# A change to a kernel

A Trainium2 kernel in raw Bass. Each change is traced through the code before it is run; then its result is given, and at the end why.

## The inputs

From the reference program:

~~~python
kernel_name = 'mk_prb_d2_jaxref_r8_89f004'
~~~

The reference program's inputs, by name, type and shape:

~~~text
L0_attn_x: float32 [2, 1024, 128]
L0_attn_bv_q: float32 [16, 8]
L0_attn_bv_k: float32 [16, 8]
L0_attn_bv_v: float32 [16, 8]
L0_ffn_gw: float32 [128, 32]
L0_ffn_gb: float32 [32]
L0_ffn_w1: float32 [32, 128, 64]
L0_ffn_b1: float32 [32, 64]
L0_ffn_w3: float32 [32, 128, 64]
L0_ffn_b3: float32 [32, 64]
L0_ffn_w2: float32 [32, 64, 128]
L0_ffn_b2: float32 [32, 128]
L0_ffn_sw1: float32 [128, 128]
L0_ffn_sb1: float32 [128]
L0_ffn_sw3: float32 [128, 128]
L0_ffn_sb3: float32 [128]
L0_ffn_sw2: float32 [128, 128]
L0_ffn_sb2: float32 [128]
L1_attn_pos_emb_k: float32 [256, 8]
L1_attn_Wq: float32 [128, 128]
L1_attn_Wk: float32 [128, 128]
L1_attn_Wv: float32 [128, 128]
L1_attn_Wproj: float32 [128, 128]
L1_ffn_gate_w: float32 [16, 128]
L1_ffn_gate_bias: float32 [16]
L1_ffn_gate_proj: float32 [16, 176, 128]
L1_ffn_up_proj: float32 [16, 176, 128]
L1_ffn_down_proj: float32 [16, 128, 176]
L1_ffn_shared_gate_w: float32 [352, 128]
L1_ffn_shared_up_w: float32 [352, 128]
L1_ffn_shared_down_w: float32 [128, 352]
~~~

## The kernel

This version passes the check below. Parts that the changes do not touch are left out, as marked.

~~~python
from contextlib import ExitStack
import concourse.bass as bass
from concourse import mybir
F32 = mybir.dt.float32
F32R = mybir.dt.float32r
BF16 = mybir.dt.bfloat16
U32 = mybir.dt.uint32
ALU = mybir.AluOpType
ACT = mybir.ActivationFunctionType
AX = mybir.AxisListType
P = 128
B, T, D = 2, 1024, 128
N = B * T
NT = N // P
H, HD = 16, 8
NB = T // P
CH = 512
NC = N // CH
EPS = 1e-5
TERMS = 3
RADIUS = 128
BAND = 3 * P
RELROW = 4 * P
# ... lines 24 to 27 left out
        self.index, self.E, self.per_group, self.top_groups = index, experts, group, top_groups
        self.G = experts // group
        self.rows = rows
# ... lines 31 to 35 left out
def view(ap, *free):
    return bass.AP(ap.tensor, ap.offset, [ap.ap[0], *[list(f) for f in free]])
def f32(ap):
    return ap.bitcast(F32)
# ... lines 40 to 42 left out
class Router:
    def __init__(self, nc, ctx, layer):
        def tile(name, shape, dt=F32):
            return ctx.enter_context(nc.sbuf_tensor(f"r{layer.index}_{name}", shape, dt))
        def sem(name):
            return ctx.enter_context(nc.semaphore(f"r{layer.index}_{name}"))
        self.layer = layer
        E, G = layer.E, layer.G
        self.sc, self.masked = tile("sc", [P, NT, E]), tile("masked", [P, NT, E])
        self.pair, self.gs = tile("pair", [P, 6, NT * G]), tile("gs", [P, NT, G])
# ... lines 53 to 59 left out
def choose(router, sb, dve, then, chosen):
    layer, k = router.layer, router.layer.index
    E, G, PG = layer.E, layer.G, layer.per_group
    sc, masked, pair, gs, cmp_a, cmp_b = router.sc, router.masked, router.pair, router.gs, router.cmp_a, router.cmp_b
# ... lines 64 to 81 left out
    one, other = view(gs[:], [G, NT], [1, G], [0, G]), view(gs[:], [G, NT], [0, G], [1, G])
# ... lines 83 to 110 left out
        ins = dve.max(top[:, t, :], masked[:, t, :])
# ... lines 112 to 114 left out
        ins = dve.max_index(topi[:, t, :], top[:, t, :], masked[:, t, :])
# ... lines 116 to 143 left out
        ins = pe.transpose(banks[t // 4][0:E + 1, (t % 4) * P:(t % 4 + 1) * P], router.cw[:, t, :], sb["const"][:, C_ID:C_ID + P])
# ... lines 145 to 160 left out
def prepare(nc, d, sb, scr, router):
    layer = router.layer
    k = layer.index
    with ExitStack() as ctx:
        def tile(name, shape, dt=F32):
            return ctx.enter_context(nc.sbuf_tensor(f"{name}_{k}", shape, dt))
        def sem(name):
            return ctx.enter_context(nc.semaphore(f"{name}_{k}"))
        E, G, PG = layer.E, layer.G, layer.per_group
# ... lines 170 to 174 left out
        bank = [ctx.enter_context(nc.psum_tensor(f"bank{i}_{k}", [P, CH], F32)) for i in range(8)]
# ... lines 176 to 180 left out
            ecol = tile("ecol", [P, 2])
# ... lines 182 to 184 left out
        loaded, x_loaded = sem("loaded"), sem("x_loaded")
        var_ready, rstd_ready, xn_ready = sem("var_ready"), sem("rstd_ready"), sem("xn_ready")
        turned, hi_ready, lo_ready = sem("turned"), sem("hi_ready"), sem("lo_ready")
        gw_ready, logits_ready, exp_in, exp_ready = sem("gw_ready"), sem("logits_ready"), sem("exp_in"), sem("exp_ready")
        step, stored, att_ready = sem("step"), sem("stored"), sem("att_ready")
        back, x_ready, w_ready, proj_ready, proj_hi, proj_used = (sem("back"), sem("x_ready"), sem("w_ready"),
                                                        sem("proj_ready"), sem("proj_hi"), sem("proj_used"))
        ident = sb["const"][:, C_ID:C_ID + P]
# ... lines 193 to 375 left out
def sigmoid_attention(nc, d, sb, scr, router):
    SCALE = 4.0 * HD ** -0.5
    HALF, QUARTER = T // 2, T // 4
    PAIRS = B * H // 2
    with ExitStack() as ctx:
        def tile(name, shape, dt=F32):
            return ctx.enter_context(nc.sbuf_tensor("a0_" + name, shape, dt))
        def sem(name):
            return ctx.enter_context(nc.semaphore("a0_" + name))
        qs = tile("q", [P, 2, HALF], F32R)
        ks = tile("k", [P, 2, T], F32R)
        vs = tile("v", [P, 2, NB, 32])
        probs = tile("probs", [P, 4, T])
        ys = tile("y", [P, 2, QUARTER])
        st = [ctx.enter_context(nc.psum_tensor(f"a0_st{i}", [P, T], F32)) for i in range(2)]
        acc = [ctx.enter_context(nc.psum_tensor(f"a0_acc{i}", [P, CH], F32)) for i in range(2)]
        qk_loaded = [sem(f"qk_loaded{s}") for s in range(2)]
        y_stored = [sem(f"y_stored{s}") for s in range(2)]
        cleared, v_ready, st_ready, masked = sem("cleared"), sem("v_ready"), sem("st_ready"), sem("masked")
        passed = sem("passed")
        sig_done = sem("sig_done")
        probs_used = sem("probs_used")
        y_saved = sem("y_saved")
        step = sem("step")
        banks = [st[c // 2][:, c % 2 * CH:(c % 2 + 1) * CH] for c in range(NC)]
        block = ctx.enter_context(nc.Block())
        @block.sync
        def _(sp):
            def load(n, s):
                for g in range(2):
                    rows = slice(64 * g, 64 * g + TERMS * HD)
                    sp.dma_start(f32(qs[rows, s, :]), scr["q0h"][:, bass.ds(n, 1), :, g * HALF:(g + 1) * HALF]
                                 .rearrange("w a r t -> w (a r) t")).then_inc(qk_loaded[s], 16)
                    sp.dma_start(f32(ks[rows, s, :]), scr["k0h"][:, bass.ds(n, 1)]
                                 .rearrange("w a r t -> w (a r) t")).then_inc(qk_loaded[s], 16)
# ... lines 411 to 429 left out
        def _(pool):
# ... lines 431 to 433 left out
            def mask(i, t):
                j = t % NB
                pool.wait_ge(sig_done, 16 * i + t + 3)
                part = probs[:, j % 4, j * P:(j + 1) * P]
# ... lines 438 to 453 left out
        def _(pe):
            def scores(i, t):
                s, j = t // NB % 2, t % NB
                if j == 0:
                    pe.wait_ge(qk_loaded[s], 64 * i + 64 * (t // (2 * NB)) + 64)
                pe.wait_ge(sig_done, 16 * i + t + 1)
                for g in range(2):
                    lo = max(j * P - g * HALF, 0)
                    if lo < HALF:
                        rows = slice(64 * g, 64 * g + TERMS * HD)
                        ins = pe.matmul(st[j % 2][:, g * HALF + lo:(g + 1) * HALF], ks[rows, s, j * P:(j + 1) * P],
                                        qs[rows, s, lo:HALF], start=True, stop=True)
                ins.then_inc(st_ready, 1)
            def values(i, t):
                s, j = t // NB, t % NB
                if j == 0:
                    pe.wait_ge(v_ready, 2 * i + s + 1)
                    pe.wait_ge(y_saved, 2 * i + s + 1)
                pe.wait_ge(masked, 16 * i + t + 1)
                for r in range(4):
                    lo = max(j * P - r * QUARTER, 0)
                    if lo < QUARTER:
                        ins = pe.matmul(acc[s][32 * r:32 * r + 32, lo:QUARTER], vs[:, s, j, :],
                                        probs[:, j % 4, r * QUARTER + lo:(r + 1) * QUARTER],
                                        start=(j == 0), stop=(j == 2 * r + 1))
                ins.then_inc(probs_used, 1)
# ... lines 480 to 489 left out
            pe.wait_ge(sig_done, 8 * B * H + 2)
            weights_turned(router, sb, pe, banks)
        @block.scalar
        def _(act):
            act.sem_inc(sig_done, 2)
            with act.Fori(0, PAIRS // 4) as i:
                for t in range(8 * NB):
                    j = t % NB
                    act.wait_ge(st_ready, 64 * i + t + 1)
                    act.wait_ge(probs_used, 64 * i + t + 1)
                    act.activation(probs[:, j % 4, j * P:], st[j % 2][:, j * P:], ACT.Sigmoid, scale=SCALE).then_inc(sig_done, 1)
            weights_hi(router, sb, act, banks)
        @block.vector
        def _(dve):
            count = [0]
            def then(ins):
                count[0] += 1
                ins.then_inc(step, 1)
                dve.wait_ge(step, count[0])
            dve.sem_inc(y_saved, 2)
            dve.sem_inc(probs_used, 4)
            for s in range(2):
                dve.sem_inc(y_stored[s], 16)
            for _ in choose(router, sb, dve, then, router.sc):
                pass
            with dve.Fori(0, PAIRS) as i:
                for s in range(2):
                    dve.wait_ge(probs_used, 16 * i + 8 * s + 8 + 4)
                    dve.wait_ge(y_stored[s], 64 * i + 16)
                    dve.tensor_copy(ys[:, s, :], acc[s][:, 0:QUARTER]).then_inc(y_saved, 1)
            weights_lo(router, sb, dve, banks)
# ... lines 521 to 810 stand in the diff
def experts(nc, d, sb, scr, layer):
    k = layer.index
    E, CK = layer.E, layer.chunks
    K = len(CK)
    R = layer.rows
    with ExitStack() as ctx:
        def tile(name, shape, dt=F32):
            return ctx.enter_context(nc.sbuf_tensor(f"f{k}_{name}", shape, dt))
        def sem(name):
            return ctx.enter_context(nc.semaphore(f"f{k}_{name}"))
# ... lines 821 to 831 left out
        gate = tile("gate", [P, 2, CH]); up = tile("up", [P, 2, CH]); hid = tile("hid", [P, 2, CH])
        hid_hi = tile("hid_hi", [P, 4, CH], F32R); hid_lo = tile("hid_lo", [P, 4, CH], F32R)
        if k == 1:
            yv, ysum = sb["xn"], sb["v"]
            y_hi, y_lo = tile("y_hi", [P, N], F32R), tile("y_lo", [P, N], F32R)
            wp = tile("wp", [P, D]); wp_hi = tile("wp_hi", [P, D], F32R); wp_lo = tile("wp_lo", [P, D], F32R)
        else:
            yv = tile("yv", [P, N])
        yT = sb["yT"]
        def pb(name):
            return ctx.enter_context(nc.psum_tensor(f"f{k}_{name}", [P, CH], F32))
        g_ps, u_ps, c_ps = [pb(f"g{i}") for i in range(2)], [pb(f"u{i}") for i in range(2)], [pb(f"c{i}") for i in range(2)]
# ... lines 844 to 850 stand in the diff
        y_ready, turned, out_ready, out_stored = sem("y_ready"), sem("turned"), sem("out_ready"), sem("out_stored")
        names = [("w1", 0), ("w3", 1), ("w2", 2), ("sel", 3)]
        block = ctx.enter_context(nc.Block())
        def pieces(m, c0, c1):
            if m != 2:
                return [(P, c0 * P, min(c1 * P, R))]
            full = R // P
# ... lines 858 to 860 left out
        def _(sp):
            if k == 0:
                sp.dma_start(b1[:], d["b1"]).then_inc(small, 16)
                sp.dma_start(b3[:], d["b3"]).then_inc(small, 16)
                sp.dma_start(b2[0:E + 1, :], d["b2"]).then_inc(small, 16)
                sp.dma_start(b2[LO_ROW:LO_ROW + E + 1, :], d["b2"]).then_inc(small, 16)
                sp.dma_start(yv[:].rearrange("p (b t) -> p b t", b=B), scr["y0"]).then_inc(att_loaded, 16)
            else:
                sp.dma_start(wp[:], d["wproj"]).then_inc(small, 16)
            def load(n):
                c0, c1 = groups[n]
                s = n % 2
                if n >= 2:
                    sp.wait_ge(raw_lo, n - 1)
                for name, m in names:
                    for rows, a, b in pieces(m, c0, c1):
                        dst = raw[0:rows, s, m, a - c0 * P:b - c0 * P]
                        if m == 2:
                            sp.dma_start(dst.rearrange("p (c n) -> p c n", n=D),
                                         d[f"w2_{k}"][a:a + (b - a) // P * rows].rearrange("(c p) n -> p c n", p=rows)).then_inc(raw_loaded[s], 16)
                        else:
                            sp.dma_start(dst, d[f"{name}_{k}"][:, a:b]).then_inc(raw_loaded[s], 16)
# ... lines 883 to 892 stand in the diff
                load(n)
            if k == 1:
                for t in range(NC):
                    sp.wait_ge(out_ready, t + 1)
                    sp.dma_start(d["out"].rearrange("(c t p) d -> c p t d", p=P, t=4)[t], sb["x"][:, 4 * t:4 * t + 4, :]).then_inc(out_stored, 16)
                sp.wait_ge(out_stored, 16 * NC)
        def raw_count(n):
            return sum(len(pieces(m, *groups[g])) for g in range(n % 2, n + 1, 2) for m in range(4))
        def split_hi(eng, n, copy):
            c0, c1 = groups[n]
            eng.wait_ge(raw_loaded[n % 2], 16 * raw_count(n))
            for m in range(4):
                for rows, a, b in pieces(m, c0, c1):
                    ins = copy((*w_hi, sel)[m][0:rows, a:b], raw[0:rows, n % 2, m, a - c0 * P:b - c0 * P])
            ins.then_inc(raw_hi, 1)
        def split_lo(eng, n):
            c0, c1 = groups[n]
            eng.wait_ge(raw_hi, n + 1)
# ... lines 911 to 916 left out
        def _(pe):
# ... lines 918 to 970 left out
        def _(act):
# ... lines 972 to 999 left out
        def _(pool):
# ... lines 1001 to 1013 left out
        def _(dve):
            count = [0]
# ... lines 1016 to 1034 left out
            with dve.Fori(0, NC) as ti:
# ... lines 1036 to 1041 left out
                for c in range(K):
# ... lines 1043 to 1054 left out
                    if k == 1 and K - 6 <= c < K - 2:
                        at = c - (K - 6)
                        if at == 0:
                            dve.wait_ge(att_loaded, 32)
                        else:
                            dve.wait_ge(quotient_step, ti * 3 + at)
                        quotient[at]().then_inc(quotient_step if at < 3 else att_ready, 1)
# ... lines 1062 to 1066 left out
            if k == 1:
                for c in range(NC):
                    dve.wait_ge(turned, c + 1)
                    part = sb["x"][:, 4 * c:4 * c + 4, :]
                    bank = (z_ps, g_ps[0])[c % 2]
                    dve.tensor_tensor(part, bank[:].rearrange("p (t d) -> p t d", d=D), part, ALU.add).then_inc(out_ready, 1)
def two_layers(nc, d):
    with ExitStack() as ctx:
        def tile(name, shape, dt=F32):
            return ctx.enter_context(nc.sbuf_tensor(name, shape, dt))
        sb = {
            "const": tile("const", [P, C_ALL]),
            "x": tile("x", [P, NT, D]), "xn": tile("xn", [P, NT, D]),
            "x_hi": tile("x_hi", [P, N], F32R), "x_lo": tile("x_lo", [P, N], F32R),
            "v": tile("v", [P, N]),
            "cw_split": tile("cw_split", [P, N], F32R),
            "yT": tile("yT", [P, N]),
        }
        scr = {}
        for name in ("q0", "k0", "q1", "ka", "kb"):
            whole = nc.dram_tensor("scr_" + name, (TERMS, B, P, T), F32, kind="Internal").ap()
            scr[name] = whole.rearrange("w b p t -> w p b t")
            scr[name + "h"] = whole.rearrange("w b (h r) t -> w (b h) r t", r=HD)
# ... lines 1090 to 1102 stand in the diff
            sigmoid_attention(nc, d, sb, scr, router)
        experts(nc, d, sb, scr, L0)
        with ExitStack() as stage:
            router = Router(nc, stage, L1)
            prepare(nc, d, sb, scr, router)
            softmax_attention(nc, d, sb, scr, router)
        experts(nc, d, sb, scr, L1)
def selection(layer, np):
    sel = np.zeros((P, layer.rows), np.float32)
    per = 64 if layer.index == 0 else 176
    for r in range(layer.rows):
# ... lines 1114 to 1125 left out
def laid_out(inputs, np):
# ... lines 1127 to 1133 left out
    out = {
# ... lines 1135 to 1152 left out
        "ecol": np.stack([np.tile(pos[RADIUS], H), np.tile(pos[RADIUS - 1], H)], 1),
        "emb": np.tile(by_offset, (TERMS, 1)),
# ... lines 1155 to 1170 left out
~~~

## The check

Each version is built for the chip and then run in the instruction-level simulator with its race detector on. The run must end, and the outputs must be finite and agree with the reference within bounds. A version can fail by a data race, a semaphore race, a deadlock, NaN or inf, wrong values, a read of memory that it has not written, or a refusal by the build. The simulator fills memory that was never written with NaN and refuses most reads of bytes that still belong to an earlier tile. The race detector takes semaphore waits and drains, with what follows from them, as order. Queue order serves between TensorE's matmuls and transposes, except in the row-tile case below; on another engine it does not order a compute instruction's write after an earlier compute instruction's read, whatever the distance. It also counts as data races, when nothing orders them, two engines on one PSUM bank and 32-partition quadrant, reads included; two matmuls from different row tiles of one tiling mode into one bank and quadrant; and two Pool instructions in which different Q7 cores both read or both write the same 16 partitions, the cores being counted from each operand's start partition. A wait on an engine's compute instruction covers its earlier compute instructions. Most reads of SBUF or PSUM bytes last written under another tensor's name are refused, padding included.

## Change 1, to the kernel above

~~~diff
--- before.py
+++ after.py
@@ -521,290 +521,318 @@
 def softmax_attention(nc, d, sb, scr, router):
     SCALE = HD ** -0.5
     K3 = TERMS * HD
-    MROW = 32
-    LEAD = 6
-    BLOCKS = B * H * NB
-    RD = 16
+    MROW = K3
+    PAIRS = B * H // 2
+    HALF, QUARTER = T // 2, T // 4
+    SLOTS = 16 * PAIRS
+    LS = 14
+    LR = LS + 8
+    RING = 16
     with ExitStack() as ctx:
         def tile(name, shape, dt=F32):
             return ctx.enter_context(nc.sbuf_tensor("a1_" + name, shape, dt))
         def sem(name):
             return ctx.enter_context(nc.semaphore("a1_" + name))
         qs = tile("q", [P, 2, T], F32R)
-        ks = [tile(n, [P, 2, T // 2], F32R) for n in ("ka", "kb")]
-        vs = tile("v", [P, 2, NB, 32])
-        probs = tile("probs", [P, 8, T])
-        rel_sb = tile("rel", [P, 4, BAND]); rel_raw = tile("rel_raw", [P, 4, BAND])
-        rel_part = [tile(f"rel_part{n}", [P, 8, BAND], BF16) for n in range(3)]
-        rel_rest = tile("rel_rest", [P, 4, BAND])
-        negmax = tile("negmax", [P, 4]); ys = tile("y", [P, 2, P])
-        ident_b = tile("ident_b", [P, P], BF16)
-        emb = tile("emb", [K3, 3, BAND]); emb_hi = tile("emb_hi", [K3, BAND], F32R); emb_all = tile("emb_all", [K3, BAND], F32R)
-        ecol = tile("ecol", [K3, 4]); zeros = tile("zeros", [P, P])
-        s_ps = ctx.enter_context(nc.psum_tensor("a1_s_ps", [P, T], F32))
+        ka, kb = tile("ka", [P, 2, T], F32R), tile("kb", [P, 2, T], F32R)
+        vs = tile("v", [P, 2, 2, NB, 32])
+        probs = tile("probs", [P, 4, T])
+        rel_sb = tile("rel", [P, 4, 2, BAND])
+        rel_raw = tile("rel_raw", [P, RING, 2, BAND])
+        part = tile("part", [P, 2, 2, 2, 4])
+        negmax = tile("negmax", [P, 2, 2, 4])
+        rows_sb = tile("rows", [8, 2, P], F32R)
+        ys = tile("y", [P, 2, QUARTER])
+        ident_r = tile("ident_r", [P, P], F32R)
+        emb = tile("emb", [P, 3, BAND]); emb_hi = tile("emb_hi", [P, BAND], F32R); emb_all = tile("emb_all", [P, BAND], F32R)
+        ecol = tile("ecol", [P, 4]); zeros = tile("zeros", [P, P])
+        duo = [ctx.enter_context(nc.psum_tensor(f"a1_duo{i}", [P, T], F32)) for i in range(3)]
         rel_ps = ctx.enter_context(nc.psum_tensor("a1_rel_ps", [P, CH], F32))
         acc = ctx.enter_context(nc.psum_tensor("a1_acc_ps", [P, CH], F32))
-        st = [ctx.enter_context(nc.psum_tensor(f"a1_st_ps{i}", [P, T], F32)) for i in range(2)]
         ident = sb["const"][:, C_ID:C_ID + P]
-        max_row = rel_ps[0:1, BAND:BAND + P]
-        loaded, cleared, step, emb_ready, zeroed = sem("loaded"), sem("cleared"), sem("step"), sem("emb_ready"), sem("zeroed")
-        q_loaded = [sem(f"q_loaded{s}") for s in range(2)]
-        k_loaded = [sem(f"k_loaded{s}") for s in range(2)]
+        max_rows = rel_ps[0:8, BAND:BAND + P]
+        loaded, cleared, step, emb_ready, zeroed, ones_ready = (sem("loaded"), sem("cleared"), sem("step"), sem("emb_ready"),
+                                                                sem("zeroed"), sem("ones_ready"))
+        guarded = sem("guarded")
+        qk_loaded = [sem(f"qk_loaded{s}") for s in range(4)]
         rel_written = [sem(f"rel_written{s}") for s in range(4)]
         rel_read = [sem(f"rel_read{s}") for s in range(4)]
+        row_stored = [sem(f"row_stored{s}") for s in range(2)]
         y_stored = [sem(f"y_stored{s}") for s in range(2)]
-        rel_ready, rel_saved, hi_ready, lo_ready = sem("rel_ready"), sem("rel_saved"), sem("hi_ready"), sem("lo_ready")
-        s_ready, max_ready, row_ready, row_saved = sem("s_ready"), sem("max_ready"), sem("row_ready"), sem("row_saved")
-        st_ready, v_ready = sem("st_ready"), sem("v_ready")
-        passed = sem("passed")
-        rest_ready, mid_ready = sem("rest_ready"), sem("mid_ready")
-        exp_done = sem("exp_done")
-        pv_done = sem("pv_done")
-        y_saved = sem("y_saved")
+        rel_ready, saved_act, saved_dve = sem("rel_ready"), sem("saved_act"), sem("saved_dve")
+        s_ready, part_ready, max_ready, row_ready, row_saved = (sem("s_ready"), sem("part_ready"), sem("max_ready"),
+                                                                sem("row_ready"), sem("row_saved"))
+        st_ready, exp_done, v_ready, pv_done, y_saved = sem("st_ready"), sem("exp_done"), sem("v_ready"), sem("pv_done"), sem("y_saved")
         def wait(eng, s, value):
-            if not isinstance(value, int) or value > 0:
+            if value > 0:
                 eng.wait_ge(s, value)
-        def pipeline(eng, one):
-            for k in range(-LEAD, 4):
-                one(0, k)
-            with eng.Fori(0, BLOCKS // 16 - 1) as i:
-                for k in range(4, 20):
-                    one(i, k)
-            for k in range(BLOCKS - 12, BLOCKS + 4):
-                one(0, k)
-        def there(k, lead=0):
-            return 0 <= k + lead < BLOCKS
-        def slot(k):
-            return k // NB % 2
-        banks = [st[c // 2][:, c % 2 * CH:(c % 2 + 1) * CH] for c in range(NC)]
+        def rows(pair, hd, count):
+            g = 2 * (pair % 2) + hd
+            return slice(32 * g, 32 * g + count)
+        def home(pair):
+            return pair // 2 % 2
+        def on_act(r):
+            return r % 4 != 3
+        def saved_before(r):
+            return sum(on_act(x) for x in range(r)), sum(not on_act(x) for x in range(r))
+        slots = range(-LR, SLOTS + 4)
+        job_of = {}
+        for n in slots:
+            if 0 <= n + LS < SLOTS:
+                job_of["s", n + LS] = len(job_of)
+            if 0 <= n < SLOTS:
+                job_of["t", n] = len(job_of)
+        at_job = {v: k for k, v in job_of.items()}
+        def bank_pair(kind, index):
+            return duo[job_of[kind, index] % 3]
+        banks = [duo[c // 2][:, c % 2 * CH:(c % 2 + 1) * CH] for c in range(NC)]
         block = ctx.enter_context(nc.Block())
         @block.sync
         def _(sp):
-            sp.dma_start(emb[:, 0, :], d["emb"]).then_inc(loaded, 16)
-            sp.dma_start(ecol[:], d["ecol24"]).then_inc(loaded, 16)
             sp.wait_ge(zeroed, 1)
-            sp.dma_start(scr["rel"][:, :, 0:P - 1].rearrange("s p u -> p s u"), view(zeros[:], [0, RD], [1, P - 1])).then_inc(loaded, 16)
-            sp.wait_ge(loaded, 48)
-            sp.wait_ge(cleared, 4)
-            def load(name, dst, n, s, loaded):
-                for g in range(2):
-                    src = scr[name][:, bass.ds(n, 1)]
-                    if name != "q1h":
-                        src = src[:, :, :, g * (T // 2):(g + 1) * (T // 2)]
-                    sp.dma_start(f32(dst[64 * g:64 * g + K3, s, :]), src.rearrange("w a r t -> w (a r) t")).then_inc(loaded[s], 16)
-            def one(i, k):
-                if k == -LEAD:
-                    load("q1h", qs, 0, 0, q_loaded)
-                    load("kah", ks[0], 0, 0, k_loaded)
-                    load("kbh", ks[1], 0, 0, k_loaded)
-                if there(k, 5):
-                    x = k + 5
-                    sp.wait_ge(rel_written[x % 4], 64 * i + 16 * (x // 4) + 16)
-                    sp.sem_inc(passed, 1)
-                    wait(sp, lo_ready, 16 * i + x - 3)
-                    sp.sem_inc(passed, 1)
-                    row = scr["rel"][x % RD]
-                    skewed = bass.AP(row.tensor, row.offset + P - 1, [[RELROW - 1, P], [1, BAND]])
-                    sp.dma_start(rel_raw[:, x % 4, :], skewed).then_inc(rel_read[x % 4], 16)
-                if there(k, 6):
-                    x = k + 6
-                    sp.wait_ge(rel_saved, 16 * i + x + 1)
-                    sp.sem_inc(passed, 1)
-                    sp.dma_start(scr["rel"][x % RD, :, P - 1:P - 1 + BAND], rel_sb[:, x % 4, :]).then_inc(rel_written[x % 4], 16)
-                if k >= 0 and k - k % NB + NB < BLOCKS and k % NB < 3:
-                    first = k - k % NB
-                    if k == first:
-                        wait(sp, st_ready, 16 * i + k)
-                        sp.sem_inc(passed, 1)
-                    name, dst, loaded_ = (("q1h", qs, q_loaded), ("kah", ks[0], k_loaded), ("kbh", ks[1], k_loaded))[k % NB]
-                    load(name, dst, 2 * i + k // NB + 1, slot(k + NB), loaded_)
-                if k >= 4 and k % 4 == 3:
-                    batch = k // 4 - 1
-                    sp.wait_ge(y_saved, 4 * i + batch + 2)
-                    sp.sem_inc(passed, 1)
-                    for q in range(4):
-                        tile_i = batch % 2 * 4 + q
-                        sp.dma_start(scr["y1s"][bass.ds(2 * i + batch // 2, 1), :, tile_i * P:(tile_i + 1) * P].rearrange("a r n -> (a r) n"),
-                                     ys[32 * q:32 * q + 2 * HD, batch % 2, :]).then_inc(y_stored[batch % 2], 16)
-            pipeline(sp, one)
+            for g in range(4):
+                sp.dma_start(emb[32 * g:32 * g + K3, 0, :], d["emb"]).then_inc(loaded, 16)
+                sp.dma_start(ecol[32 * g:32 * g + K3, :], d["ecol24"]).then_inc(loaded, 16)
+            sp.wait_ge(cleared, 1)
+            sp.dma_start(scr["rel"][:, :, :, 0:P - 1].rearrange("s h p u -> p (s h) u"),
+                         view(zeros[:], [0, 2 * RING], [1, P - 1])).then_inc(guarded, 16)
+            sp.wait_ge(ones_ready, 2)
+            def load(pair):
+                for hd in range(2):
+                    to = rows(pair, hd, K3)
+                    for name, dst in (("q1h", qs), ("kah", ka), ("kbh", kb)):
+                        sp.dma_start(f32(dst[to, home(pair), :]), scr[name][:, 2 * pair + hd]).then_inc(qk_loaded[pair % 4], 16)
+            for n in slots:
+                if n == -LR:
+                    for pair in range(4):
+                        load(pair)
+                if n >= 8 and n % 16 == 0 and n // 16 + 3 < PAIRS:
+                    pair = n // 16 + 3
+                    sp.wait_ge(st_ready, 16 * (pair - 4) + 16)
+                    load(pair)
+                r = n + LR - 1
+                if r % 2 == 1 and r < SLOTS:
+                    e = r // 2
+                    act_n, dve_n = saved_before(r + 1)
+                    wait(sp, saved_act, act_n)
+                    wait(sp, saved_dve, dve_n)
+                    if e >= RING:
+                        sp.wait_ge(rel_read[e % 4], 16 * ((e - RING) // 4 + 1))
+                    if e == 0:
+                        sp.wait_ge(guarded, 16)
+                    sp.dma_start(scr["rel"][e % RING, :, :, P - 1:P - 1 + BAND].rearrange("h p u -> p h u"),
+                                 rel_sb[:, e % 4, :, :]).then_inc(rel_written[e % 4], 16)
+                r = n + LR - 3
+                if r > 0 and r % 2 == 1 and r < SLOTS:
+                    e = r // 2
+                    sp.wait_ge(rel_written[e % 4], 16 * (e // 4 + 1))
+                    wait(sp, rel_read[e % 4], 16 * (e // 4))
+                    if e >= RING:
+                        pair, j = (e - RING) // NB, (e - RING) % NB
+                        sp.wait_ge(st_ready, 16 * pair + j // 4 * 8 + min(j + 1, NB - 1) + 1)
+                    row = scr["rel"][e % RING]
+                    skewed = bass.AP(row.tensor, row.offset + P - 1, [[RELROW - 1, P], [P * RELROW, 2], [1, BAND]])
+                    sp.dma_start(rel_raw[:, e % RING, :, :], skewed).then_inc(rel_read[e % 4], 16)
+                m = n + LS - 3
+                if m % 8 == 7 and 0 <= m < SLOTS:
+                    h = m // 8
+                    pair, x = h // 2, h % 2
+                    sp.wait_ge(row_saved, h + 1)
+                    for hd in range(2):
+                        to = 32 * (2 * (pair % 2) + hd) + MROW
+                        sp.dma_start(f32(qs[to:to + 1, home(pair), x * HALF:(x + 1) * HALF]),
+                                     f32(rows_sb[4 * hd:4 * hd + 4, h % 2, :])).then_inc(row_stored[h % 2], 16)
+                if (n - 4) % 8 == 7 and 0 <= n - 4 < SLOTS:
+                    h = (n - 4) // 8
+                    pair, x = h // 2, h % 2
+                    sp.wait_ge(y_saved, h + 1)
+                    for hd in range(2):
+                        for c in range(2):
+                            b, head = pair // (H // 2), 2 * pair % H + hd
+                            at = x * HALF + c * QUARTER
+                            for w in range(2):
+                                sp.dma_start(scr["y1c"][w, b, head, :, at:at + QUARTER],
+                                             ys[32 * (2 * hd + c) + HD * w:32 * (2 * hd + c) + HD * (w + 1), h % 2, :]).then_inc(y_stored[h % 2], 16)
             for s in range(2):
-                sp.wait_ge(y_stored[s], 64 * (BLOCKS // 8) + 16)
+                sp.wait_ge(y_stored[s], 16 * 8 * PAIRS)
         @block.gpsimd
         def _(pool):
-            pool.memset(zeros[:], 0.0).then_inc(zeroed, 1)
-            pool.memset(vs[:], 0.0).then_inc(zeroed, 1)
-            pool.memset(f32(qs[:]), 0.0).then_inc(cleared, 1)
-            for t_ in ks:
-                pool.memset(f32(t_[:]), 0.0).then_inc(cleared, 1)
+            pool.memset(emb[:], 0.0)
+            pool.memset(ecol[:], 0.0).then_inc(zeroed, 1)
+            pool.memset(zeros[:], 0.0).then_inc(cleared, 1)
+            pool.memset(f32(ka[:]), 1.0).then_inc(ones_ready, 1)
+            pool.memset(f32(kb[:]), 1.0).then_inc(ones_ready, 1)
+            pool.memset(vs[:], 0.0).then_inc(cleared, 1)
+            pool.wait_ge(cleared, 2)
+            pool.memset(vs[:, :, :, :, HD:2 * HD], 1.0).then_inc(cleared, 1)
             pool.wait_ge(cleared, 3)
-            pool.wait_ge(zeroed, 2)
-            pool.memset(vs[:, :, :, HD:2 * HD], 1.0).then_inc(zeroed, 1)
-            pool.wait_ge(zeroed, 3)
-            def one(i, k):
-                if there(k, 4):
-                    x = k + 4
-                    pool.wait_ge(hi_ready, 16 * i + x + 1)
-                    rest = rel_rest[:, x % 4, :]
-                    wait(pool, lo_ready, 16 * i + x - 3)
-                    pool.tensor_tensor(rest, rel_raw[:, x % 4, :], rel_part[0][:, x % 8, :], ALU.subtract).then_inc(rest_ready, 1)
-                if there(k, 3):
-                    x = k + 3
-                    rest = rel_rest[:, x % 4, :]
-                    pool.wait_ge(mid_ready, 16 * i + x + 1)
-                    pool.tensor_tensor(rel_part[2][:, x % 8, :], rest, rel_part[1][:, x % 8, :], ALU.subtract).then_inc(lo_ready, 1)
-                if there(k) and k % NB == 2:
-                    n = 2 * i + k // NB
-                    wait(pool, pv_done, 16 * i + 8 * (k // NB) - 4)
-                    pool.tensor_copy(vs[:, slot(k), :, 0:HD], sb["v"][:, bass.ds(n * (NB * HD), NB * HD)]
-                                     .rearrange("p (j d) -> p j d", d=HD)).then_inc(v_ready, 1)
-            pipeline(pool, one)
+            for pair in range(PAIRS):
+                if pair >= 2:
+                    pool.wait_ge(pv_done, 16 * (pair - 2) + 16)
+                pool.tensor_copy(vs[:, pair % 2, :, :, 0:HD],
+                                 sb["v"][:, 2 * pair * NB * HD:2 * (pair + 1) * NB * HD]
+                                 .rearrange("p (h j d) -> p h j d", h=2, d=HD)).then_inc(v_ready, 1)
         @block.tensor
         def _(pe):
+            def free_pair(kind, index):
+                before = at_job.get(job_of[kind, index] - 3)
+                if before is not None:
+                    pe.wait_ge(part_ready if before[0] == "s" else exp_done, before[1] + 1)
+            def offsets(r):
+                pair, j, hd = r // 16, r % 16 // 2, r % 2
+                if r % 16 == 0:
+                    pe.wait_ge(qk_loaded[pair % 4], 96 * (pair // 4 + 1))
+                act_n, dve_n = saved_before(r)
+                wait(pe, *((saved_act, act_n) if on_act(r - 1) else (saved_dve, dve_n)))
+                to = rows(pair, hd, K3)
+                pe.matmul(rel_ps[:, 0:BAND], qs[to, home(pair), j * P:(j + 1) * P], emb_all[to, :],
+                          start=True, stop=True).then_inc(rel_ready, 1)
+            def scores(m):
+                pair, j, x = m // 16, m % 16 // 2, m % 2
+                out = bank_pair("s", m)
+                edge = min(max(j + 2, 4 * x), 4 * x + 4)
+                for kv, a, b in ((kb, edge, 4 * x + 4), (ka, 4 * x, edge)):
+                    if a < b:
+                        for hd in range(2):
+                            to = rows(pair, hd, K3)
+                            at = hd * CH - 4 * x * P
+                            ins = pe.matmul(out[:, at + a * P:at + b * P], qs[to, home(pair), j * P:(j + 1) * P],
+                                            kv[to, home(pair), a * P:b * P], start=True, stop=True)
+                return ins
+            def scores_band(m):
+                pair, j, x = m // 16, m % 16 // 2, m % 2
+                a, b = max(j - 1, 4 * x), min(j + 2, 4 * x + 4)
+                if a >= b:
+                    return None
+                out, e = bank_pair("s", m), 8 * pair + j
+                pe.wait_ge(rel_read[e % 4], 16 * (e // 4 + 1))
+                for hd in range(2):
+                    at = hd * CH - 4 * x * P
+                    ins = pe.matmul(out[:, at + a * P:at + b * P], ident_r[:],
+                                    rel_raw[:, e % RING, hd, (a - j + 1) * P:(b - j + 1) * P].bitcast(F32R),
+                                    start=False, stop=True, skip_group_check=True)
+                return ins
+            def turned(n):
+                pair, x, kt = n // 16, n % 16 // 8, n % 8
+                out = bank_pair("t", n)
+                edge = min(max(kt - 1, 4 * x), 4 * x + 4)
+                for kv, a, b in ((kb, 4 * x, edge), (ka, edge, 4 * x + 4)):
+                    if a < b:
+                        for hd in range(2):
+                            to = rows(pair, hd, K3 + 1)
+                            at = hd * CH - 4 * x * P
+                            ins = pe.matmul(out[:, at + a * P:at + b * P], kv[to, home(pair), kt * P:(kt + 1) * P],
+                                            qs[to, home(pair), a * P:b * P], start=True, stop=True)
+                return ins
+            def turned_band(n):
+                pair, x, kt = n // 16, n % 16 // 8, n % 8
+                out = bank_pair("t", n)
+                ins = None
+                for j in range(max(kt - 1, 4 * x), min(kt + 2, 4 * x + 4)):
+                    for hd in range(2):
+                        at = hd * CH + (j - 4 * x) * P
+                        c = (kt - j + 1) * P
+                        ins = pe.matmul(out[:, at:at + P], rel_raw[:, (8 * pair + j) % RING, hd, c:c + P], ident,
+                                        is_transpose=True, start=False, stop=True, skip_group_check=True)
+                return ins
+            def values(n):
+                pair, x, kt = n // 16, n % 16 // 8, n % 8
+                if n % 16 == 0:
+                    pe.wait_ge(v_ready, pair + 1)
+                if kt == 0:
+                    wait(pe, y_saved, n // 8)
+                pe.wait_ge(exp_done, n + 1)
+                for hd in range(2):
+                    for c in range(2):
+                        to = 32 * (2 * hd + c)
+                        at = hd * CH + c * QUARTER
+                        ins = pe.matmul(acc[to:to + 32, 0:QUARTER], vs[:, pair % 2, hd, kt, :], probs[:, n % 4, at:at + QUARTER],
+                                        start=(kt == 0), stop=(kt == NB - 1))
+                ins.then_inc(pv_done, 1)
             pe.wait_ge(emb_ready, 2)
-            def one(i, k):
-                if there(k, 2):
-                    x = k + 2
-                    pe.wait_ge(max_ready, 16 * i + x + 1)
-                    if there(k, 5):
-                        pe.wait_ge(rel_saved, 16 * i + k + 6)
-                    wait(pe, row_saved, 16 * i + x)
-                    pe.matmul(max_row, negmax[:, x % 4:x % 4 + 1], ident, start=True, stop=True).then_inc(row_ready, 1)
-                if there(k, 3):
-                    x = k + 3
-                    tile_i = x % NB
-                    if x % NB == 0:
-                        pe.wait_ge(k_loaded[slot(x)], 64 * i + 64 * (x // 16) + 64)
-                    wait(pe, max_ready, 16 * i + x)
-                    pe.wait_ge(hi_ready, 16 * i + x + 1)
-                    for g in range(2):
-                        rows = slice(64 * g, 64 * g + K3)
-                        j0, j1 = 4 * g, 4 * g + 4
-                        edge = min(max(tile_i + 2, j0), j1)
-                        for kv, a, b in ((ks[1], edge, j1), (ks[0], j0, edge)):
-                            if a < b:
-                                ins = pe.matmul(s_ps[:, a * P:b * P], qs[rows, slot(x), tile_i * P:(tile_i + 1) * P],
-                                                kv[rows, slot(x), (a - j0) * P:(b - j0) * P], start=True, stop=True)
-                        a, b = max(tile_i - 1, j0), min(tile_i + 2, j1)
-                        if a < b:
-                            c = (a - tile_i + 1) * P
-                            ins = pe.matmul(s_ps[:, a * P:b * P], ident_b[:], rel_part[0][:, x % 8, c:c + (b - a) * P],
-                                            start=False, stop=True, skip_group_check=True)
-                    ins.then_inc(s_ready, 1)
-                if there(k):
-                    even = k % NB - k % 2
-                    if k % 2 == 0:
-                        pe.wait_ge(row_saved, 16 * i + k + 2)
-                        pe.wait_ge(lo_ready, 16 * i + k + 2)
-                    pe.wait_ge(exp_done, 16 * i + k + 1)
-                    g = k % 2
-                    rows = slice(64 * g, 64 * g + MROW + 1)
-                    for j in range(4 * g, 4 * g + 4):
-                        both = [(0, 1), (1, 2)] if j == even + 2 else [(0, 2)]
-                        band = [h for h in range(2) if abs(j - even - h) <= 1]
-                        at = j % 4 * 2
-                        for a, b in both:
-                            kv = ks[0] if j <= even + b else ks[1]
-                            ins = pe.matmul(st[k % 2][:, (at + a) * P:(at + b) * P], kv[rows, slot(k), j % 4 * P:(j % 4 + 1) * P],
-                                            qs[rows, slot(k), (even + a) * P:(even + b) * P], start=True, stop=True)
-                        for h in band:
-                            c = (j - even - h + 1) * P
-                            for part in rel_part:
-                                ins = pe.matmul(st[k % 2][:, (at + h) * P:(at + h + 1) * P], part[:, (k - k % 2 + h) % 8, c:c + P], ident_b[:],
-                                                start=False, stop=True, skip_group_check=True)
-                    ins.then_inc(st_ready, 1)
-                if there(k, 6):
-                    x = k + 6
-                    if x % NB == 0:
-                        pe.wait_ge(q_loaded[slot(x)], 32 * i + 32 * (x // 16) + 32)
-                    wait(pe, rel_saved, 16 * i + x)
-                    wait(pe, row_saved, 16 * i + x - 3)
-                    q = qs[0:K3, slot(x), x % NB * P:(x % NB + 1) * P]
-                    pe.matmul(rel_ps[:, 0:BAND], q, emb_all[:], start=True, stop=True).then_inc(rel_ready, 1)
-                if k >= 4:
-                    batch, r = k // 4 - 1, k % 4
-                    if r == 0:
-                        pe.wait_ge(exp_done, 16 * i + k + 2)
-                        pe.wait_ge(v_ready, 2 * i + batch // 2 + 1)
-                        pe.wait_ge(y_saved, 4 * i + batch + 1)
-                    for j in (2 * r, 2 * r + 1):
-                        for q in range(4):
-                            ins = pe.matmul(acc[32 * q:32 * q + 32, 0:P], vs[:, batch // 2 % 2, j, :],
-                                            probs[:, (4 * batch + q - q % 2 + j // 4) % 8, (j % 4 * 2 + q % 2) * P:(j % 4 * 2 + q % 2 + 1) * P],
-                                            start=(j == 0), stop=(j == NB - 1))
-                    ins.then_inc(pv_done, 1)
-            pipeline(pe, one)
-            pe.wait_ge(exp_done, BLOCKS + 2)
+            for n in slots:
+                m, r, h = n + LS, n + LR, (n + LS - 2) // 8
+                if r < SLOTS:
+                    offsets(r)
+                if 0 <= m < SLOTS:
+                    free_pair("s", m)
+                    s_last = scores(m)
+                if 0 <= n < SLOTS:
+                    if n % 8 == 0:
+                        pe.wait_ge(row_stored[n // 8 % 2], 32 * (n // 16 + 1))
+                    free_pair("t", n)
+                    t_last = turned(n)
+                if 0 <= m < SLOTS:
+                    (scores_band(m) or s_last).then_inc(s_ready, 1)
+                if 0 <= n < SLOTS:
+                    (turned_band(n) or t_last).then_inc(st_ready, 1)
+                if (m - 2) % 8 == 7 and 0 <= m - 2 < SLOTS:
+                    pe.wait_ge(max_ready, h + 1)
+                    act_n, dve_n = saved_before(min(r + 1, SLOTS))
+                    wait(pe, saved_act, act_n)
+                    wait(pe, saved_dve, dve_n)
+                    pe.transpose(max_rows, negmax[:, h % 2, :, :].rearrange("p a b -> p (a b)"), ident).then_inc(row_ready, 1)
+                    pe.wait_ge(row_saved, h + 1)
+                if 0 <= n - 2 < SLOTS:
+                    values(n - 2)
             weights_turned(router, sb, pe, banks)
         @block.scalar
         def _(act):
-            act.sem_inc(exp_done, 2)
-            def one(i, k):
-                if there(k, 4):
-                    x = k + 4
-                    act.wait_ge(rel_read[x % 4], 64 * i + 16 * (x // 4) + 16)
-                    wait(act, st_ready, 16 * i + x - 7)
-                    act.activation(rel_part[0][:, x % 8, :], rel_raw[:, x % 4, :], ACT.Copy).then_inc(hi_ready, 1)
-                if there(k):
-                    act.wait_ge(st_ready, 16 * i + k + 1)
-                    wait(act, pv_done, 16 * i + 4 * (k // 4))
-                    act.activation(probs[:, k % 8, :], st[k % 2][:], ACT.Exp, scale=SCALE).then_inc(exp_done, 1)
-            pipeline(act, one)
+            for n in slots:
+                r = n + LR
+                if r < SLOTS and on_act(r):
+                    e = r // 2
+                    act.wait_ge(rel_ready, r + 1)
+                    wait(act, rel_written[e % 4], 16 * (e // 4))
+                    act.activation(rel_sb[:, e % 4, r % 2, :], rel_ps[:, 0:BAND], ACT.Copy).then_inc(saved_act, 1)
+                if 0 <= n < SLOTS:
+                    act.wait_ge(st_ready, n + 1)
+                    wait(act, pv_done, n - 3)
+                    act.activation(probs[:, n % 4, :], bank_pair("t", n)[:], ACT.Exp, scale=SCALE).then_inc(exp_done, 1)
             weights_hi(router, sb, act, banks)
         @block.vector
         def _(dve):
-            PIECES = 3
             count = [0]
             def then(ins):
                 count[0] += 1
                 ins.then_inc(step, 1)
                 dve.wait_ge(step, count[0])
-            dve.sem_inc(y_saved, 1)
-            dve.sem_inc(pv_done, 4)
-            for s in range(2):
-                dve.sem_inc(y_stored[s], 16)
-            dve.tensor_copy(ident_b[:], ident).then_inc(emb_ready, 1)
-            dve.wait_ge(cleared, 3)
-            for t_ in ks:
-                for g in range(2):
-                    ins = dve.memset(f32(t_[64 * g + MROW:64 * g + MROW + 1, :, :]), 1.0)
-            ins.then_inc(cleared, 1)
-            dve.wait_ge(loaded, 48)
+            dve.tensor_copy(ident_r[:], ident).then_inc(emb_ready, 1)
+            dve.wait_ge(loaded, 16 * 8)
             then(dve.tensor_scalar(emb[:, 1, :], emb[:, 0, :], ecol[:, 0:1], None, ALU.subtract))
             then(dve.tensor_copy(emb_hi[:], emb[:, 1, :]))
             then(dve.tensor_tensor(emb[:, 2, :], emb[:, 1, :], f32(emb_hi[:]), ALU.subtract))
             then(dve.tensor_scalar(emb[:, 2, :], emb[:, 2, :], ecol[:, 1:2], None, ALU.mult))
             dve.scalar_tensor_tensor(emb_all[:], f32(emb_hi[:]), ecol[:, 2:3], emb[:, 2, :], ALU.mult, ALU.add).then_inc(emb_ready, 1)
             choosing = choose(router, sb, dve, then, router.biased)
-            def one(i, k):
-                if 0 <= k < 4 or k >= BLOCKS - 12:
-                    for _ in range(PIECES):
-                        next(choosing, None)
-                if there(k, 2):
-                    x = k + 2
-                    dve.wait_ge(row_ready, 16 * i + x + 1)
-                    for g in range(2):
-                        row = 64 * g + MROW
-                        ins = dve.tensor_copy(qs[row:row + 1, slot(x), x % NB * P:(x % NB + 1) * P], max_row)
-                    ins.then_inc(row_saved, 1)
-                if there(k, 3):
-                    x = k + 3
-                    dve.wait_ge(rest_ready, 16 * i + x + 1)
-                    dve.tensor_copy(rel_part[1][:, x % 8, :], rel_rest[:, x % 4, :]).then_inc(mid_ready, 1)
-                if there(k, 3):
-                    x = k + 3
-                    dve.wait_ge(s_ready, 16 * i + x + 1)
-                    dve.tensor_reduce(negmax[:, x % 4:x % 4 + 1], s_ps[:], AX.X, ALU.max, negate=True).then_inc(max_ready, 1)
-                if there(k, 6):
-                    x = k + 6
-                    dve.wait_ge(rel_ready, 16 * i + x + 1)
-                    wait(dve, rel_written[x % 4], 64 * i + 16 * (x // 4))
-                    dve.tensor_copy(rel_sb[:, x % 4, :], rel_ps[:, 0:BAND]).then_inc(rel_saved, 1)
-                if k >= 4 and k % 4 == 3:
-                    batch = k // 4 - 1
-                    dve.wait_ge(pv_done, 16 * i + 4 * batch + 4 + 4)
-                    dve.wait_ge(y_stored[batch % 2], 128 * i + 64 * (batch // 2) + 16)
-                    dve.tensor_copy(ys[:, batch % 2, :], acc[:, 0:P]).then_inc(y_saved, 1)
-            pipeline(dve, one)
+            for n in slots:
+                m, r = n + LS, n + LR
+                if r < SLOTS and not on_act(r):
+                    e = r // 2
+                    dve.wait_ge(rel_ready, r + 1)
+                    wait(dve, rel_written[e % 4], 16 * (e // 4))
+                    dve.tensor_copy(rel_sb[:, e % 4, r % 2, :], rel_ps[:, 0:BAND]).then_inc(saved_dve, 1)
+                if (m - 2) % 8 == 7 and 0 <= m - 2 < SLOTS:
+                    h = (m - 2) // 8
+                    dve.wait_ge(row_ready, h + 1)
+                    if h >= 2:
+                        dve.wait_ge(row_stored[h % 2], 32 * (h // 2))
+                    dve.tensor_copy(rows_sb[:, h % 2, :], max_rows).then_inc(row_saved, 1)
+                if 0 <= m < SLOTS:
+                    dve.wait_ge(s_ready, m + 1)
+                    h, j, x = m // 8, m % 16 // 2, m % 2
+                    dve.tensor_reduce(part[:, h % 2, x, :, j % 4], bank_pair("s", m)[:].rearrange("p (h t) -> p h t", h=2),
+                                      AX.X, ALU.max, negate=True).then_inc(part_ready, 1)
+                    if m % 8 == 7:
+                        dve.wait_ge(part_ready, m + 1)
+                        wait(dve, row_ready, h - 1)
+                        dve.tensor_tensor(negmax[:, h % 2, :, :], part[:, h % 2, 0, :, :], part[:, h % 2, 1, :, :], ALU.min).then_inc(max_ready, 1)
+                if (n - 3) % 8 == 7 and 0 <= n - 3 < SLOTS:
+                    h = (n - 3) // 8
+                    dve.wait_ge(pv_done, 8 * h + 8)
+                    wait(dve, y_stored[h % 2], 128 * (h // 2))
+                    dve.tensor_copy(ys[:, h % 2, :], acc[:, 0:QUARTER]).then_inc(y_saved, 1)
+                next(choosing, None)
             for _ in choosing:
                 pass
             weights_lo(router, sb, dve, banks)
@@ -844,7 +872,7 @@
         y_ps, z_ps = pb("y"), pb("z")
         raw_loaded = [sem(f"raw_loaded{s}") for s in range(2)]
         raw_hi, raw_lo, w_ready = sem("raw_hi"), sem("raw_lo"), sem("w_ready")
-        small, att_sorted, att_loaded, att_ready, step = sem("small"), sem("att_sorted"), sem("att_loaded"), sem("att_ready"), sem("step")
+        small, att_loaded, att_ready, step = sem("small"), sem("att_loaded"), sem("att_ready"), sem("step")
         bias_ready, quotient_step = sem("bias_ready"), sem("quotient_step")
         g_ready, u_ready, gate_ready, up_ready, hid_ready = sem("g_ready"), sem("u_ready"), sem("gate_ready"), sem("up_ready"), sem("hid_ready")
         hi_ready, lo_ready, down_done = sem("hi_ready"), sem("lo_ready"), sem("down_done")
@@ -883,10 +911,6 @@
             load(0)
             load(1)
             if k == 1:
-                for w in range(2):
-                    for b in range(B):
-                        sp.dma_start(scr["y1c"][w, b], scr["y1"][w, b]).then_inc(att_sorted, 16)
-                sp.wait_ge(att_sorted, 64)
                 for w, t_ in enumerate((yv, ysum)):
                     sp.dma_start(flat(t_).rearrange("p (b t) -> p b t", b=B), scr["y1r"][w]).then_inc(att_loaded, 16)
             for n in range(2, len(groups)):
@@ -1090,13 +1114,10 @@
         y0 = nc.dram_tensor("scr_y0", (B * H, HD, T), F32, kind="Internal").ap()
         scr["y0h"] = y0
         scr["y0"] = y0.rearrange("(b h) r t -> (h r) b t", b=B)
-        y1 = nc.dram_tensor("scr_y1", (B * H, 2 * HD, T), F32, kind="Internal").ap()
-        scr["y1s"] = y1
-        scr["y1"] = y1.rearrange("(b h) (w r) t -> w b h r t", b=B, w=2)
         y1c = nc.dram_tensor("scr_y1c", (2, B, H, HD, T), F32, kind="Internal").ap()
         scr["y1c"] = y1c
         scr["y1r"] = y1c.rearrange("w b h r t -> w (h r) b t")
-        scr["rel"] = nc.dram_tensor("scr_rel", (16, P, RELROW), F32, kind="Internal").ap()
+        scr["rel"] = nc.dram_tensor("scr_rel", (16, 2, P, RELROW), F32, kind="Internal").ap()
         with ExitStack() as stage:
             router = Router(nc, stage, L0)
             prepare(nc, d, sb, scr, router)
~~~

### Trace

1. The hunks, in order.
   - Constants: MROW 24, SLOTS 256, LS 14, LR 22, RING 16.
   - Tiles: ka/kb full length, `rel_raw` 16 slots, `probs` 4 slots, new `part`, `rows_sb`, `ident_r`; PSUM is `duo[0..2]`, `rel_ps`, `acc`.
   - Semaphores: `qk_loaded[4]`, `saved_act`/`saved_dve`, `part_ready`, `row_stored[2]`, `guarded`, `ones_ready`.
   - All five engines are rewritten as unrolled slots −22..259.
   - experts: the copy y1 → y1c and `att_sorted` go. two_layers: y1 is dropped and `scr_rel` gains a head dim.

2. Space. PSUM: three duos of two banks, plus rel and acc, make 8. SBUF of a1: q/ka/kb 24576, vs 4096, probs 16384, rel 12288, rel_raw 49152, part and negmax 192, rows 1024, ys 2048, ident_r 512, emb tiles 7680, ecol and zeros 528: 118480 bytes. The printed shared tiles other than const add 57344, giving 175824 of about 212992. The const and router sizes are left out, so no total can be formed; 37168 bytes remain for them.

3. Startup. `emb` and `ecol` are memset before `zeroed`; eight loads give `loaded` 128, which DVE awaits. `zeros` gives `cleared` 1, and SP then writes the guard columns. SP waits `ones_ready` 2 before loading ka/kb. Is qs row 24 read unwritten? offsets and scores take `rows(pair, hd, K3)`, 24 partitions; only `turned` takes 25. ka/kb row 24 keeps 1.0, since loads cover rows 0..23 of each 32-group. vs is zeroed, then set to ones behind `cleared` 2, and copies follow `cleared` 3.

4. Loads. A pair brings 6 DMAs = 96; PE waits `96 * (pair // 4 + 1)`. Pairs 0..3 take distinct (home, group) places. Pair 4 is loaded at n = 16 after `st_ready` 16, the last turned of pair 0. The last load is pair 15 at n = 192, after `st_ready` 192. Increments of pair+4 on the same semaphore follow PE work that itself waited for pair.

5. rel_ps. offsets(r) waits for the save of r−1: r = 4 waits `saved_dve` 1, r = 5 waits `saved_act` 4; r = 0 asks for 0 and is skipped. The transpose into columns 384..511 of this bank could collide with a save in flight, but PE waits both counts through r, and afterwards `row_saved` h+1 before the next offsets. ACT and DVE saves are chained through PE, so they do not meet on the bank either. Could the slot lock up? ACT saves before its exp wait, and DVE saves before its `row_ready` wait. It does not.

6. Relative ring. The write of e needs both saves, and for e ≥ 16 the read of e−16. The read of e waits its write and the previous read on its semaphore, so the counts are clean. Overwriting `rel_raw` e−16: for pair 0, j = 4 the last turned band is n = 8+5 = 13, and the line waits 0+8+5+1 = 14. For j = 0 it waits 2, which covers n = 1. SP issues read e at slot 2e−18; PE wants it from m = 2e, slot 2e−14. Skew: partition p reads columns 127−p..510−p, inside guard plus band (0..510).

7. Duo rotation. Jobs 0..13 are s0..s13, then s14 = 14, t0 = 15, s15 = 16, t1 = 17. t0 waits `part_ready` 13 (job 12 = s12); s15 waits job 13 = s13. Mid-run, s(m) waits exp n−2 and t(n) waits the reduce of m−1. At the tail, t243 waits s255. ACT's exp n−2 needs `pv_done` n−5, made at PE slot n−4, so no cycle.

8. PSUM flags. Two `start=True` matmuls share a bank when both kb and ka parts exist, and the Trainium skill's PSUM page says such a start clears the whole bank's written bits. Would the band then overwrite? The ka part is issued last. In scores it covers blocks below j+2, with the band j−1..j+1; in turned it covers kt−1 upward, where the band lies. Every band column keeps its bits set. When ka is empty, the band is empty too: j = 0, x = 1 gives a = 4, b = 2.

9. Row tiles. hd 0 and hd 1 sit on different row groups, which would race in one bank, but `hd * CH` gives each its own bank. rel_ps alternates row groups with a save wait between. Band matmuls use K = 128, a different tiling mode, so the row-tile rule does not catch them. Starts are 0/32/64/96, as the TensorE page asks.

10. Does the fp32 `is_transpose=True, start=False` band add? The PSUM page says only that 1- and 2-byte transposes never accumulate; for fp32 it reports the written bit set, and the Trainium skill does not state the fp32 add outright. The general rule of a matmul without start is to add where the bit is set. Input, identity and output are all fp32. The block `c = (kt - j + 1) * P` of tile j transposed gives keys on partitions and queries on columns, as needed.

11. Maxima. m = 0..7 fill `part[:, 0, x, hd, j]`; min over x of negated maxima gives 8 columns; the transpose puts partition 4·hd + j%4 in `rows_sb`. The DMA moves [4,128] into a [1,512] row at x·HALF. The element order agrees; differing shapes also occur for [3,8,T] into [24,T] in the loads.
    part reuse by h+2 is a write after a DVE read: the DVE rows copy of h waits `row_ready`, whose PE transpose waited `max_ready`, and it stands before m = 8(h+2). Closed. negmax reuse waits `row_ready` h−1.

12. Row delivery. SP stores h at slot 8h−4 after `row_saved`, made at slot 8h−5; PE waits `row_stored` 32·(h//2+1) at slot 8h. Rounding of the row shifts numerator and denominator alike.

13. Values. acc quadrants 2hd+c each get start at kt = 0. `y_saved` h is awaited in PE slot 8h+2; DVE makes it in slot 8h+2 too, after a reduce whose PE inputs precede `values` there. No cycle. probs slot n%4 waits `pv_done` n−3. `y_stored` gets 128 per h, 16 halves each: 2048 = 16·8·16. y1c rows come from ys 8w, values then sums, and SP waits for all of them before experts reads.

14. Removed waits. PE's `exp_done` wait before weights_turned is gone. values(255) waits `exp_done` 256, and `max_ready` 32 covers the last reduce, so the duos are free. `att_sorted` guarded copies that no longer exist. The bodies of choose and weights_* are left out.

15. Weighing. Every order traced closes, and the values agree. The riskiest new access is the fp32 transpose accumulating onto the turned scores: the ka-last order in `turned` leaves its bits set, and the fp32 add itself rests on the general flag rule. Smaller doubts are the unseen space total and a builder check on the transpose or the bitcast operand. The forecast is a pass.

Verdict before the run: it passes the check (chance of passing: 77 in 100).

### Result

The version read memory that it had not written, or went out of bounds.

~~~text
RuntimeError: Attempt to read data for sbuf tensor a1_rel (id: 98) accessed memory that's potentially conflicting with
  - k_lo0_1 (line 166, 
~~~

## Trying a fix

The message, cut after `line 166`, says that a read of `a1_rel`, the tile `rel_sb`, met bytes belonging to `k_lo0_1`; 98 is the id of `a1_rel`, and line 166 stands with the other tensor. The only printed reader of `rel_sb` is the sync engine's DMA to `scr["rel"]`. At the first slot, n = -22, `r = n + LR - 1` is -1. Python gives -1 % 2 == 1 and e = -1, so the new guard admits it. `saved_before(0)` is (0, 0), both waits are skipped, and `rel_sb` slot 3 is sent unwritten to ring row 15. It also gives `rel_written[3]` 16 too many. The guard has to start at pair 0; extra waits could not cure a nonexistent write. The skewed read already has `r > 0`; the other printed slot guards have lower bounds.

~~~diff
--- before.py
+++ after.py
@@ -612,5 +612,5 @@
                     load(pair)
                 r = n + LR - 1
-                if r % 2 == 1 and r < SLOTS:
+                if r > 0 and r % 2 == 1 and r < SLOTS:
                     e = r // 2
                     act_n, dve_n = saved_before(r + 1)
~~~

The first write is now e = 0 at r = 1, behind `saved_act` 2 and `guarded` 16. Each `rel_written` semaphore receives 16 per real e, so the waits of 16 * (e // 4) and 16 * (e // 4 + 1) count the right DMAs. No tile or wait is added. What the early stop may have hidden is the fp32 transpose that accumulates onto the turned scores, and a race in the long pipeline; the orders recounted there close. Chance of passing: 77 in 100.

The patched version passed the check.

The run confirms that the phantom transfer was the only fault the check found; the patched version was not run on a chip. The patch cures it: one lower bound drops a transfer with no valid source, and no order, overlap or part of the change is given up. The cause says "the other printed slot guards have lower bounds". That is false of `if r < SLOTS:` on the tensor engine, and of the guards of the saves on the scalar and vector engines, which test `r < SLOTS` and `on_act(r)`. There `r` is `n + LR`, which starts at 0 and needs no lower bound.

## Why change 1 failed

The rule is the check's own: most reads of bytes last written under another tensor's name are refused, and this DMA's read was one. Before the change, `there(k, 6)` tested `0 <= k + lead`, so no index below 0 reached the DMA that reads `rel_sb`.

The extra count is a fault of its own on a chip. The skewed read of e = 3 could pass its wait before the real write of e = 3 lands. The Trainium skill's DMA page says that a dependent DMA must wait for the first one's completion semaphore, since the queue does not order them. A chip could thus read stale offsets.

The trace in hindsight. Step 6 went wrong. It says "The write of e needs both saves" and "the counts are clean", having assumed that e starts at 0. The first trip of the sync engine was never run through `r = n + LR - 1`. The printed code shows the contrast a few lines on, where the skewed read has `if r > 0 and r % 2 == 1`.

Step 3, on startup, checked `qs`, ka/kb and vs for unwritten reads but not `rel_sb`. Step 15's "Every order traced closes" fails with step 6, since `rel_written[3]` is 16 ahead from the start. Step 1 is loose in saying that all five engines run over slots −22..259: the gpsimd body loops over `range(PAIRS)`, which has no part in the failure. The doubts of steps 10 and 15 about the fp32 transpose, the space and the builder did not come true: the patched version passed with those lines unchanged.

To carry over. When a software pipeline is unrolled over slots that begin below zero, put the very first slot into each shifted index and look for a lower bound: in Python a negative odd number still gives `% 2 == 1`, and negative ring indices wrap to valid slots. Count any such extra transfer's semaphore increment too.
